# A change to a kernel

A Trainium2 kernel in raw Bass. Each change is traced through the code before it is run; then its result is given, and at the end why.

## The inputs

From the reference program:

~~~python
kernel_name = 'mk_adaln_d1_jaxref_r2_3463e7'
_drawn_inputs = setup_inputs
def setup_inputs(seed: int=0):
    np.random.seed(seed)
    _w = jnp.asarray
    def _L0_attn_setup():
        import jax, jax.numpy as jnp
        import numpy as np
        D_MODEL = 512
        N_HEAD = 16
        SEG = 128
        HEAD_DIM = D_MODEL // N_HEAD
        SCALE = 1.0 / HEAD_DIM ** 0.5
        key = jax.random.key(seed)
        ks = jax.random.split(key, 9)
        B, L, D = (4, 2048, D_MODEL)
        s = 1.0 / np.sqrt(D)
        x = jax.random.normal(ks[0], (B, L, D), dtype=jnp.float32)
        Wq = jax.random.uniform(ks[1], (D, D), jnp.float32, -s, s)
        bq = jax.random.uniform(ks[2], (D,), jnp.float32, -s, s)
        Wk = jax.random.uniform(ks[3], (D, D), jnp.float32, -s, s)
        bk = jax.random.uniform(ks[4], (D,), jnp.float32, -s, s)
        Wv = jax.random.uniform(ks[5], (D, D), jnp.float32, -s, s)
        bv = jax.random.uniform(ks[6], (D,), jnp.float32, -s, s)
        Wo = jax.random.uniform(ks[7], (D, D), jnp.float32, -s, s)
        bo = jax.random.uniform(ks[8], (D,), jnp.float32, -s, s)
        return {'x': x, 'Wq': Wq, 'bq': bq, 'Wk': Wk, 'bk': bk, 'Wv': Wv, 'bv': bv, 'Wo': Wo, 'bo': bo}
    _L0_attn_in = _L0_attn_setup()
    def _L0_ffn_setup():
        import jax, jax.numpy as jnp
        import numpy as np
        B, S, D, H, E = (8, 1024, 512, 2048, 16)
        key = jax.random.key(seed)
        ks = jax.random.split(key, 4)
        sd = 1.0 / np.sqrt(D).astype(np.float32)
        sh = 1.0 / np.sqrt(H).astype(np.float32)
        return {'x': jax.random.normal(ks[0], (B, S, D), jnp.float32), 'Wg': jax.random.normal(ks[1], (D, E), jnp.float32) * sd, 'bg': jnp.zeros((E,), jnp.float32), 'W1': jax.random.normal(ks[2], (E, D, H), jnp.float32) * sd, 'b1': jnp.zeros((E, H), jnp.float32), 'W2': jax.random.normal(ks[3], (E, H, D), jnp.float32) * sh, 'b2': jnp.zeros((E, D), jnp.float32)}
    _L0_ffn_in = _L0_ffn_setup()
    _L0_c = _w((lambda *s: np.random.randn(*s).astype(np.float32) * 0.05)(4, 512))
    _L0_wmod = _w((lambda *s: np.random.randn(*s).astype(np.float32) * 0.05)(512, 6 * 512) * 512 ** (-0.5))
    _d = {'L0_attn_x': _L0_attn_in['x'], 'L0_attn_Wq': _L0_attn_in['Wq'], 'L0_attn_bq': _L0_attn_in['bq'], 'L0_attn_Wk': _L0_attn_in['Wk'], 'L0_attn_bk': _L0_attn_in['bk'], 'L0_attn_Wv': _L0_attn_in['Wv'], 'L0_attn_bv': _L0_attn_in['bv'], 'L0_attn_Wo': _L0_attn_in['Wo'], 'L0_attn_bo': _L0_attn_in['bo'], 'L0_ffn_Wg': _L0_ffn_in['Wg'], 'L0_ffn_bg': _L0_ffn_in['bg'], 'L0_ffn_W1': _L0_ffn_in['W1'], 'L0_ffn_b1': _L0_ffn_in['b1'], 'L0_ffn_W2': _L0_ffn_in['W2'], 'L0_ffn_b2': _L0_ffn_in['b2'], 'L0_c': _L0_c, 'L0_wmod': _L0_wmod}
    _x0 = _d['L0_attn_x']
    _d['L0_attn_x'] = jax.random.normal(jax.random.fold_in(jax.random.key(seed), 1), (4, 2048, 512), dtype=_x0.dtype)
    del _x0
    return _d
def setup_inputs(seed=0):
    import zlib
    import numpy as np
    out = dict(_drawn_inputs(seed))
    spreads = {'L0_ffn_bg': (0.0, 0.466), 'L0_ffn_b1': (0.0, 0.8), 'L0_ffn_b2': (0.0, 0.8)}
    factors = {'L0_attn_bq': 25.503, 'L0_attn_bk': 64.0, 'L0_attn_bv': 6.748, 'L0_attn_bo': 7.74}
    for name, (base, spread) in spreads.items():
        noise = np.random.default_rng([zlib.crc32(name.encode()), seed]).standard_normal(out[name].shape)
        drawn = base * np.exp(spread * noise) if base else spread * noise
        out[name] = jnp.asarray(drawn.astype(out[name].dtype))
    for name, factor in factors.items():
        out[name] = (out[name] * factor).astype(out[name].dtype)
    return out
~~~

## The kernel

This version passes the check below. Parts that the changes do not touch are left out, as marked.

~~~python
from contextlib import ExitStack
import concourse.bass as bass
from concourse import mybir
F32 = mybir.dt.float32
F32R = mybir.dt.float32r
BF16 = mybir.dt.bfloat16
I32 = mybir.dt.int32
ACT = mybir.ActivationFunctionType
ALU = mybir.AluOpType
AX_X = mybir.AxisListType.X
P = 128
GS = 4
ROWS = GS * P
# ... lines 14 to 20 left out
SA, CA, GA, SB, CB, GB, VC = range(7)
class Group:
    def __init__(self, half, par):
        self.half, self.par, self.n = half, par, half * 2 + par
    def plus(self, k):
        q = self.par + k
        return Group(self.half + q // 2, q % 2)
def build_block(nc, x, wq, bq, wk, bk, wv, bv, wo, bo, wg, bg, w1, b1, w2, b2, cond, wmod, out):
    NBATCH, L, D = x.shape
    T = NBATCH * L
    KC = D // P
    NG = T // ROWS
# ... lines 33 to 35 left out
    H = w1.shape[2]
# ... lines 37 to 39 left out
    HC = HB // P
    assert D == 512 and ROWS == 512 and CAP == ROWS and KC == 4 and HC == 4 and NSEG == 64 and NB % 2 == 0
    x_rows = x.rearrange("b l d -> (b l) d")
    out_rows = out.rearrange("b l d -> (b l) d")
    mod_dram = nc.dram_tensor("mod_rows", (NBATCH, 7, D), F32, kind="Internal").ap()
    qc_dram = nc.dram_tensor("query_consts", (NBATCH, 1), F32, kind="Internal").ap()
# ... lines 46 to 74 left out
    ident = keep("ident", [P, P], F32)
# ... lines 76 to 105 left out
    sb_col, cb_col = sc_t, bk_cols
    q_const = keep("q_const", [P, 4], F32)
# ... lines 108 to 117 left out
    first_sel, first_pick, tile_no, slot_no, place, first_key, first_tab, first_f = over(
# ... lines 119 to 127 left out
    xr = over(r_xr, ("xr0", full, F32), ("xr1", full, F32))
    gt, = over(r_gt, ("gt", full, F32))
    u_hi, u_lo = over(r_u, ("u_hi", full, F32R), ("u_lo", full, F32R))
    h2 = over(r_h2, ("h2_0", full, F32), ("h2_1", full, F32))
    h2t, = over(r_h2t, ("h2t", full, F32))
# ... lines 133 to 136 left out
    ga_tab, cb_tab, sb_tab, vc_tab = over(r_tab, *((f"{k}_tab", batch_rows, F32) for k in ("ga", "cb", "sb", "vc")))
# ... lines 138 to 149 left out
    modr, sc_rows = over(r_h2, ("modr", [NBATCH, 7, D], F32), ("sc_rows", [NBATCH, D], F32))
# ... lines 151 to 162 left out
    raw = over(r_raw0, ("raw0", full, F32)) + over(r_xa, ("raw1", full, F32), ("raw2", full, F32)) \
        + over(r_ht, ("raw3", full, F32))
    w1_hi, w1_lo, w2_hi, w2_lo = [None] * 2, [None] * 2, [None] * 2, [None] * 2
    w1_hi[0], w1_lo[0] = over(r_m, ("w1_hi0", full, F32R), ("w1_lo0", full, F32R))
    w1_hi[1], w1_lo[1] = over(r_v, ("w1_hi1", full, F32R), ("w1_lo1", full, F32R))
# ... lines 168 to 170 left out
    xh, = over(r_gt, ("xh", full, F32))
# ... lines 172 to 182 left out
    banks = [stack.enter_context(nc.psum_tensor(f"bank{i}", [P, 512], F32)) for i in range(8)]
    big, (t1_last, pt_bank, lg_bank, pos_bank) = banks[:4], banks[4:]
    s_bank = big[3]
    y_bank, h_bank = banks[:4], banks[4:]
    def sem(name):
        return stack.enter_context(nc.semaphore(name))
# ... lines 189 to 192 left out
    cond_in, bias_in, wv_in, wo_in, summ_in = (sem(f"{k}_in") for k in ("cond", "bias", "wv", "wo", "summ"))
    wqk_in = [sem(f"wqk_in{k}") for k in range(KC)]
    wm_in = [sem(f"wm_in{i}") for i in range(6)]
    wg_in, bg_in, bo_in, bqk_in, b1_in = (sem(f"{k}_in") for k in ("wg", "bg", "bo", "bqk", "b1"))
    pro_full, pro_evac = sem("pro_full"), sem("pro_evac")
# ... lines 198 to 204 stand in the diff
    gsum_masked, gsum_negb, gsum_exp, gsum_prob = (sem(f"gsum_{k}") for k in ("masked", "negb", "exp", "prob"))
    g_gated, g_stored, table_cleared = (sem(k) for k in ("g_gated", "g_stored", "table_cleared"))
    x_in = [sem(f"x_in{i}") for i in range(2)]
    xr_in = [sem(f"xr_in{i}") for i in range(2)]
    xr_summed = [sem(f"xr_summed{i}") for i in range(2)]
    ln1_step, ln1_ready, ln1_rstd, xn_done = (sem(k) for k in ("ln1_step", "ln1_ready", "ln1_rstd", "xn_done"))
    t1_full, ht_full, ht_split, qc_raw, qc_ready = (sem(k) for k in (
        "t1_full", "ht_full", "ht_split", "qc_raw", "qc_ready"))
    gt_full, gt_done, u_full, u_hi_done, u_split = (sem(k) for k in (
        "gt_full", "gt_done", "u_full", "u_hi_done", "u_split"))
    s_full, mx_step, negb_ready, exp_done, prec_ready, prob_ready = (sem(k) for k in (
        "s_full", "mx_step", "negb_ready", "exp_done", "prec_ready", "prob_ready"))
    pt_full, pt_hi_done, pt_split, av_full, av_taken = (sem(k) for k in (
        "pt_full", "pt_hi_done", "pt_split", "av_full", "av_taken"))
    x2_ready, ln2_step, ln2_ready, ln2_rstd, xn2_done, h2_ready = (sem(k) for k in (
        "x2_ready", "ln2_step", "ln2_ready", "ln2_rstd", "xn2_done", "h2_ready"))
    x2_stored = [sem(f"x2_stored{i}") for i in range(2)]
    shift_stored = [sem(f"shift_stored{i}") for i in range(2)]
    h2_stored = [sem(f"h2_stored{i}") for i in range(2)]
    h2t_full, h2t_done, parts_full, parts_out, lg_full = (sem(k) for k in (
        "h2t_full", "h2t_done", "parts_full", "parts_out", "lg_full"))
# ... lines 226 to 231 left out
    w1_in = [sem(f"w1_in{i}") for i in range(2)]
    w2_in = [sem(f"w2_in{i}") for i in range(2)]
    w1_hi_done, w1_hi_half, w1_split, w2_hi_done, w2_split = (sem(k) for k in (
        "w1_hi_done", "w1_hi_half", "w1_split", "w2_hi_done", "w2_split"))
    first_in, xh_cleared = sem("first_in"), sem("xh_cleared")
    first_step, first_ready, first_full = (sem(k) for k in ("first_step", "first_ready", "first_full"))
    rows_cleared, xo_in, b2_in = sem("rows_cleared"), sem("xo_in"), sem("b2_in")
    xh_in = [sem(f"xh_in{j}") for j in range(GS)]
# ... lines 240 to 253 left out
    def batch_of(g):
        return g.n // GPB
    def group_rows(rows, g):
        return rows[bass.ds(g.n * ROWS, ROWS), :].rearrange("(s p) d -> p s d", p=P)
# ... lines 258 to 269 left out
    Z3, Z2, Z1, Z = (Group(NG // 2 - 2 + q // 2, q % 2) for q in range(4))
# ... lines 271 to 284 left out
    @block.sync
    def _(sp):
        def w_rows(w):
# ... lines 288 to 293 stand in the diff
        sp.dma_start(sc_rows[:], cond).then_inc(cond_in, 16)
        for i, b in enumerate((bq, bk, bv)):
            sp.dma_start(bias_rows[KC * i:KC * (i + 1), :], b.rearrange("(c p) -> c p", p=P)).then_inc(bias_in, 16)
# ... lines 297 to 303 left out
        load_x(Group(0, 0))
        for i, b in enumerate((bq, bk)):
            sp.dma_start(bqk[:, i, :], b.rearrange("(a d) -> a d", a=1).to_broadcast([NBATCH, D])).then_inc(bqk_in, 16)
        sp.dma_start(g_x[:], x_rows.rearrange("(n p) d -> n p d", p=P)[:, 0, :]).then_inc(summ_in, 16)
        sp.dma_start(bo_row[:], bo.rearrange("(a d) -> a d", a=1)).then_inc(bo_in, 16)
        sp.dma_start(bg_bc[:], bg.rearrange("(a d) -> a d", a=1).to_broadcast([P, E])).then_inc(bg_in, 16)
# ... lines 310 to 313 left out
        sp.wait_ge(init_made, 2)
        sp.dma_start(table_dram.rearrange("(p a) c -> p a c", p=P), table_init[:]).then_inc(table_cleared, 16)
        sp.wait_ge(pro_full, FIRST4 + 1)
# ... lines 317 to 325 stand in the diff
            seg = slice(b * (NSEG // NBATCH), (b + 1) * (NSEG // NBATCH))
            sp.dma_start(g_b[seg, :], mod_dram[b:b + 1, VC, :].to_broadcast([NSEG // NBATCH, D])).then_inc(vcg_in, 16)
            sp.dma_start(q_const_g[seg, :], qc_dram[b:b + 1, :].to_broadcast([NSEG // NBATCH, 1])).then_inc(vcg_in, 16)
        sp.dma_start(vc_tab[:], spread(VC, P)).then_inc(tab_in, 16)
# ... lines 330 to 340 stand in the diff
        sp.dma_start(cb_tab[:], spread(CB, P)).then_inc(late_tab_in, 16)
        sp.wait_ge(table_cleared, 16)
        sp.dma_start(sb_tab[:], spread(SB, P)).then_inc(late_tab_in, 16)
        def iteration(i, cur, prev, load2):
            if cur:
                if not isinstance(i.n, int) or i.n >= 2:
# ... lines 347 to 358 stand in the diff
            if prev:
                g = i.plus(-1)
                sp.wait_ge(x2_ready, 4 * g.n + 4)
                sp.dma_start(group_rows(out_rows, g), xr[g.par][:]).then_inc(x2_stored[g.par], 16)
        iteration(Group(0, 0), True, False, True)
        iteration(Group(0, 1), True, True, True)
        with sp.Fori(1, NG // 2 - 1) as half:
            for par in range(2):
                iteration(Group(half, par), True, True, True)
        def load_w1(n, par):
            sp.dma_start(raw[2 * par][:], w1_block(n)).then_inc(w1_in[par], 16)
        def load_w2(n, par):
            sp.dma_start(raw[2 * par + 1][:], w2_block(n)).then_inc(w2_in[par], 16)
# ... lines 372 to 380 left out
        for n in range(NG - 2, NG):
            iteration(Group(n // 2, n % 2), True, True, False)
        sp.wait_ge(s_full, NG)
        sp.wait_ge(qc_raw, 4 * NG)
# ... lines 385 to 388 left out
        for par in range(2):
            sp.wait_ge(scattered[par], 16 * GS * (NG // 2 - 1))
        sp.wait_ge(u_full, 4 * NG)
        slots = table_dram.rearrange("(e p j) c -> p e j c", p=P, j=GS)
        sp.dma_start(first_tab[:], slots[:, 0, :, :]).then_inc(first_in, 16)
        for par in range(2):
            sp.wait_ge(scattered[par], 16 * GS * (NG // 2))
        sp.dma_start(table[:], slots).then_inc(table_in, 16)
        sp.dma_start(b2_bc[:], b2[0:1, :].to_broadcast([P, D])).then_inc(b2_in, 16)
        def expert(e, first, last):
            for b in range(NB):
# ... lines 400 to 406 left out
                if b == 1 and not first:
                    sp.wait_ge(y_taken, 4 * e)
                    stand_alone(sp, sp_passed)
                    sp.dma_start(b2_bc[:], b2[bass.ds(e, 1), :].to_broadcast([P, D])).then_inc(b2_in, 16)
# ... lines 411 to 414 left out
        for par in range(2):
            sp.wait_ge(x2_stored[par], 16 * (NG // 2))
# ... lines 417 to 419 left out
    def _(pe):
# ... lines 421 to 500 left out
        def g_tile(g, j):
# ... lines 502 to 506 left out
            last.then_inc(gt_full, 1)
# ... lines 508 to 588 left out
        def attend(g, s):
            split3(pe, big[s][:, :], pt_hi[:, s, :], pt_lo[:, s, :], u_hi[:, s, :], u_lo[:, s, :], True, True) \
                .then_inc(av_full, 1)
        def values(s):
# ... lines 593 to 595 left out
            last.then_inc(u_full, 1)
        def router(g):
            pe.wait_ge(h2t_done, 4 * g.n + 4)
# ... lines 599 to 602 left out
        def scores(g, bank):
# ... lines 604 to 608 left out
            last.then_inc(s_full, 1)
        def keep_busy(times, bank):
            for _ in range(times):
                pe.matmul(bank[:, :], ident[:], ga_tab[:, 0, :], start=True, stop=True)
        def last_turns():
            scores(Z, t1_last)
            router(Z2)
            for s in range(GS):
                pe.wait_ge(av_taken, 4 * Z1.n + s + 1)
                values(s)
                if s == 0:
                    pe.wait_ge(parts_out, Z2.n + 1)
                    turn_parts()
                elif s == 1:
                    ranks(Z2)
                elif s == 2:
                    pe.wait_ge(lg_step, Z2.n + 1)
                    pe.wait_ge(prob_ready, Z.n + 1)
                    turn_probs()
            pe.wait_ge(pt_split, Z.n + 1)
            for s in range(GS):
                pe.wait_ge(u_split, 4 * Z.n + s + 1)
# ... lines 631 to 637 stand in the diff
            router(Z1)
            pe.wait_ge(parts_out, Z1.n + 1)
            turn_parts()
            def first_slots(which):
                pe.wait_ge(first_ready, which + 1)
                for s in range(GS):
                    last = pe.matmul(t1_last[:, 0:GS], first_sel[:, which, s, :], first_pick[:, which, s, :],
                                     start=(which == 0 and s == 0), stop=(which == 1 and s == GS - 1))
                if which == 1:
                    last.then_inc(first_full, 1)
            for s in range(GS):
                if s == GS - 1:
                    ranks(Z1)
                pe.wait_ge(xn2_done, 4 * Z.n + s + 1)
                for k in range(KC):
                    last = pe.transpose(big[k][:, chunk(s)], h2[Z.par][:, s, chunk(k)], ident[:])
                    if s == GS - 1:
                        last.then_inc(h2t_full, 1)
            keep_busy(3, lg_bank)
            router(Z)
            pe.wait_ge(parts_out, Z.n + 1)
            pe.wait_ge(lg_step, Z1.n + 1)
# ... lines 660 to 663 left out
        def iteration(i, cur, prev, prev2, nxt, prev3, last_turn=False):
# ... lines 665 to 678 left out
            if prev2:
                pe.wait_ge(h2_ready, 4 * p2.n + 4)
                for k in range(KC):
# ... lines 682 to 687 left out
                    last.then_inc(h2t_full, 1)
            if prev3:
                ranks(i.plus(-3))
            if g_tiles:
                if prev2:
                    pe.wait_ge(h2t_done, 4 * p2.n + 1)
# ... lines 694 to 697 left out
            if g_tiles:
                if prev2:
                    pe.wait_ge(h2t_done, 4 * p2.n + 2)
# ... lines 701 to 703 left out
            if prev:
                pe.wait_ge(u_split, 4 * p1.n + 4)
                pe.wait_ge(pt_split, p1.n + 1)
                if prev2:
                    pe.wait_ge(h2t_done, 4 * p2.n + 4)
# ... lines 709 to 713 left out
            if cur:
                for s in range(GS):
                    if prev:
                        pe.wait_ge(av_taken, 4 * p1.n + s + 1)
# ... lines 718 to 757 left out
        def gathered_transpose(e, rows):
            wait_past(pe, relu_done, 4 * NB * e)
            def tile(j):
                pe.wait_ge(xh_in[j], 16 * (e + 1))
# ... lines 762 to 819 left out
        def expert(e):
            rows = rows_of(e)
            rows_before = rows_of(e - 1)
            with pe.Fori(0, NB // 2) as half:
                n = NB * e + 2 * half
                hidden(n, half, 0, e, rows)
                with pe.If(half > 0):
# ... lines 827 to 829 left out
                hidden(n + 1, half, 1, e, rows)
                with pe.If(half > 0):
# ... lines 832 to 835 left out
            with pe.If(e < E - 1):
                gathered_transpose(e + 1, rows_of(e + 1))
        pe.wait_ge(pos_full, NG)
# ... lines 839 to 845 stand in the diff
            expert(e)
        results(E - 1, NB - 1, rows_of(E - 1))
    @block.scalar
    def _(act):
        def copy_out(q, dst, src, scale=1.0):
            act.wait_ge(pro_full, q + 1)
            act.activation(dst, src, ACT.Copy, scale=scale).then_inc(pro_evac, 1)
        act.wait_ge(cond_in, 16)
        act.activation(sc_tmp[:], sc_rows[:], ACT.Exp, scale=-1.0).then_inc(sc_step, 1)
        act.wait_ge(wv_in, 16)
        for k in range(KC):
            act.activation(wv_hi[:, k, :], wv_s[:, k, :], ACT.Copy).then_inc(wv_hi_done, 1)
# ... lines 858 to 861 left out
        act.activation(bias_col[:], pro_bank(BCOL)[:, 0:3 * KC], ACT.Copy)
        act.wait_ge(init_made, DVE_MADE)
        act.activation(bv_pad[:, :, 0], pro_bank(BCOL)[:, 2 * KC:3 * KC], ACT.Copy)
        act.activation(bk_cols[:], pro_bank(BCOL)[:, KC:2 * KC].unsqueeze(2).to_broadcast([P, KC, NBATCH]),
                       ACT.Copy).then_inc(pro_evac, 1)
# ... lines 867 to 869 left out
        act.activation(modr[:, VC, :], quadrant(FIRST4, 1, NBATCH), ACT.Copy)
        act.activation(modr[:, SA, :], quadrant(FIRST4, 2, NBATCH), ACT.Copy)
        act.activation(modr[:, CA, :], quadrant(FIRST4, 3, NBATCH), ACT.Copy)
# ... lines 873 to 878 left out
        act.activation(g_a[:], g_x[:], ACT.Identity, bias=NR2[0:NSEG, 0:1], scale=RS2[0:NSEG, 0:1]).then_inc(gsum_xn, 1)
        def modulate(g):
            for k in range(KC):
                act.wait_ge(t1_full, 4 * g.n + k + 1)
                act.wait_ge(pro_evac, MCOL + 1)
                for rows in (ht_hi, ht[g.par]):
                    ins = act.activation(rows[:, k, :], t1_bank(g, k)[:, :], ACT.Identity,
                                         bias=mod_col[:, 0, k, bass.ds(batch_of(g), 1)],
                                         scale=mod_col[:, 1, k, bass.ds(batch_of(g), 1)])
                ins.then_inc(ht_full, 1)
        def empty_u(g, s):
            act.wait_ge(u_full, 4 * g.n + s + 1)
            act.activation(u_hi[:, s, :], big[s][:, :], ACT.Copy).then_inc(u_hi_done, 1)
        def add_u(g, j):
            act.wait_ge(gt_full, 4 * g.n + j + 1)
            act.activation(gt[:, j, :], big[j][:, :], ACT.Identity, bias=u_col[:, j:j + 1]).then_inc(gt_done, 1)
# ... lines 895 to 908 left out
        for k in range(KC):
            ins = act.activation(gg_t[:, k, :], pro_bank(GGT)[:, k * NSEG:(k + 1) * NSEG], ACT.Identity,
                                 bias=u_col[:, k:k + 1])
# ... lines 912 to 915 left out
        act.activation(pg[:, 0:NSEG], sg[:], ACT.Exp, bias=NEGB[0:NSEG, 0:1], scale=SCALE,
# ... lines 917 to 919 left out
        act.activation(cb_col[:].rearrange("p k b -> p (k b)"), pro_bank(SCOL)[:, KC * NBATCH:2 * KC * NBATCH], ACT.Copy)
        copy_out(SCOL, sb_col[:].rearrange("p k b -> p (k b)"), pro_bank(SCOL)[:, 0:KC * NBATCH])
        copy_out(PGT, pg_t[:], pro_bank(PGT)[0:NSEG, 0:NSEG])
        empty_u(Group(0, 0), 0)
        empty_u(Group(0, 0), 1)
        copy_out(GAROW, g_b[:], pro_bank(GAROW)[0:NSEG, :])
        copy_out(TG, g_a[:], pro_bank(TG)[0:NSEG, :])
        def exps(g, bank):
            act.wait_ge(negb_ready, g.n + 1)
            for s in range(GS):
                act.activation(prob[:, s, :], bank[:, chunk(s)], ACT.Exp, bias=NEGB[:, s:s + 1], scale=SCALE,
# ... lines 931 to 934 left out
        def empty_parts(g):
            act.wait_ge(parts_full, g.n + 1)
            act.activation(logit_parts[:], lg_bank[:, :], ACT.Copy).then_inc(parts_out, 1)
        def probs_high(g):
            act.wait_ge(pt_full, g.n + 1)
            act.activation(pt_hi[:].rearrange("p s t -> p (s t)"), pt_bank[:, :], ACT.Copy).then_inc(pt_hi_done, 1)
# ... lines 941 to 976 stand in the diff
            normalise2(Z, 3)
            router_exp(Z1)
            for k in range(KC):
                act.wait_ge(h2t_full, 4 * Z.n + k + 1)
                act.activation(h2t[:, k, :], big[k][:, :], ACT.Identity,
                               bias=sb_col[:, k, batch_of(Z):batch_of(Z) + 1],
                               scale=cb_col[:, k, batch_of(Z):batch_of(Z) + 1]).then_inc(h2t_done, 1)
            empty_parts(Z)
            router_exp(Z)
        def iteration(i, cur, prev, prev2, nxt, prev3, last_turn=False):
            n = i.n
            p1, p2 = i.plus(-1), i.plus(-2)
            g_tiles = cur and not (isinstance(n, int) and n == 0)
# ... lines 990 to 996 left out
            if prev2:
                for k in range(KC):
                    act.wait_ge(h2t_full, 4 * p2.n + k + 1)
                    act.activation(h2t[:, k, :], big[(k + 2) % 4][:, :], ACT.Identity,
                                   bias=sb_col[:, k, bass.ds(batch_of(p2), 1)]).then_inc(h2t_done, 1)
# ... lines 1002 to 1035 left out
        def w2_high(n, e, b):
            act.wait_ge(w2_in[b % 2], 16 * (NB // 2 * e + b // 2 + 1))
            results_done(act, e, b)
            act.activation(w2_hi[b % 2][:], raw[2 * (b % 2) + 1][:], ACT.Copy).then_inc(w2_hi_done, 1)
        def w1_high(n, e, b):
            act.wait_ge(w1_in[b % 2], 16 * (NB // 2 * e + b // 2 + 1))
            wait_past(act, h1_full, 4 * n - 4)
            act.activation(w1_hi[b % 2][:, W1_ACT, :], raw[2 * (b % 2)][:, W1_ACT, :], ACT.Copy).then_inc(w1_hi_half, 1)
        def relu(e, b, j):
# ... lines 1045 to 1050 left out
            bias = b1_col[:, bass.ds(e * (H // P) + b * HC + j, 1)]
            act.activation(h1_hi[b % 2][:, j, :], h_bank[j][:, :], ACT.Relu, bias=bias)
            act.activation(h1_f[:, j, :], h_bank[j][:, :], ACT.Relu, bias=bias).then_inc(relu_done, 1)
# ... lines 1054 to 1059 left out
        def rows_high(e):
            for k in range(KC):
                act.wait_ge(bt_full, 4 * e + k + 1)
                act.activation(bt_hi[:, k, :], h_bank[k][:, :], ACT.Copy).then_inc(bt_hi_done, 1)
# ... lines 1064 to 1086 left out
    def _(dve):
# ... lines 1088 to 1099 left out
        dve.tensor_scalar(sc_tmp[:], sc_tmp[:], 1.0, None, ALU.add).then_inc(sc_step, 1)
# ... lines 1101 to 1115 left out
        def layer_stats(g, rows, step, ready, per_step, st, mvt, ve, mn, used, parts=P, segs=GS):
# ... lines 1117 to 1124 left out
            dve.tensor_scalar(ve[0:parts, 0:segs], mvt[0:parts, 0:segs, 1], EPS, None, ALU.add).then_inc(ready, 1)
            dve.tensor_scalar(mn[0:parts, 0:segs], mvt[0:parts, 0:segs, 0], -1.0, None, ALU.mult).then_inc(ready, 1)
        def stats1(g):
            dve.wait_ge(x_in[g.par], 16 * (g.half + 1))
# ... lines 1129 to 1156 left out
        dve.tensor_tensor(modr[:, VC, :], modr[:, VC, :], modr[:, CA, :], ALU.mult).then_inc(mod_fixed, 1)
# ... lines 1158 to 1166 left out
        def query_row(g, s):
            wait_past(dve, qc_raw, 4 * g.n + s)
            dve.scalar_tensor_tensor(out=qc_junk[:], in0=xa[g.par][:, s, :], scalar=1.0,
                                     in1=vc_tab[:, bass.ds(batch_of(g), 1), :].rearrange("p b d -> p (b d)"),
                                     op0=ALU.mult, op1=ALU.mult, accum_out=QRAW[:, s:s + 1]).then_inc(qc_raw, 1)
        def query_const(g):
            dve.wait_ge(qc_raw, 4 * g.n + 4)
# ... lines 1174 to 1190 left out
        dve.tensor_tensor(hg, hg, each_summary(0), ALU.add).then_inc(hg_step, 1)
        dve.wait_ge(gsum_xn, 1)
        dve.wait_ge(vcg_in, 32 * NBATCH)
        dve.scalar_tensor_tensor(out=g_c[:], in0=g_a[:], scalar=1.0, in1=g_b[:], op0=ALU.mult, op1=ALU.mult,
                                 accum_out=q_const[0:NSEG, 3:4]).then_inc(gsum_step, 1)
# ... lines 1196 to 1212 left out
        dve.scalar_tensor_tensor(out=MXC[0:NSEG, 0:1], in0=MX[0:NSEG, 0:1], scalar=SCALE, in1=q_const[0:NSEG, 3:4],
                                 op0=ALU.mult, op1=ALU.add).then_inc(gsum_step, 1)
        dve.wait_ge(gsum_step, 6)
        dve.tensor_tensor(NEGB[0:NSEG, 0:1], q_const[0:NSEG, 3:4], MXC[0:NSEG, 0:1], ALU.subtract).then_inc(gsum_negb, 1)
# ... lines 1217 to 1222 left out
        dve.tensor_tensor(brow[0:1, :], brow[0:1, :], bo_row[:], ALU.add).then_inc(brow_ready, 1)
# ... lines 1224 to 1229 left out
        def route_logits(g):
# ... lines 1231 to 1233 left out
            dve.tensor_reduce(lg[:], parts[:, :, 0:E, :], AX_X, ALU.add).then_inc(lg_step, 1)
            dve.wait_ge(lg_step, g.n + 1)
            dve.tensor_tensor(lg[:], lg[:], bg_bc[:].unsqueeze(1).to_broadcast(tok4), ALU.add).then_inc(route, 1)
# ... lines 1237 to 1239 left out
            dve.tensor_tensor(lg_d[:], lg[:], LG_MX.unsqueeze(2).to_broadcast(tok4), ALU.subtract).then_inc(route, 1)
            dve.wait_ge(route, r + 3)
            dve.scalar_tensor_tensor(out=lg_v[:], in0=lg_d[:], scalar=0.0, in1=eidx[:], op0=ALU.is_ge,
                                     op1=ALU.mult).then_inc(route, 1)
            dve.wait_ge(route, r + 4)
            dve.tensor_reduce(V_MIN, lg_v[:], AX_X, ALU.min).then_inc(route, 1)
            dve.wait_ge(route, r + 5)
# ... lines 1247 to 1253 stand in the diff
            dve.wait_ge(route, RT * g.n + 12)
            dve.scalar_tensor_tensor(out=part, in0=TILE, scalar=-float(P), in1=RANK, op0=ALU.mult, op1=ALU.add) \
                .then_inc(first_step, 1)
            dve.tensor_tensor(pick, TILE.unsqueeze(2).to_broadcast([P, GS, GS]), tile_no[:], ALU.is_equal) \
                .then_inc(first_step, 1)
            dve.wait_ge(first_step, f + 1)
            dve.scalar_tensor_tensor(out=key, in0=V_MIN, scalar=float(KEY_STEP), in1=part, op0=ALU.mult, op1=ALU.add) \
                .then_inc(first_step, 1)
            dve.wait_ge(first_step, f + 2)
            dve.tensor_tensor(pick, pick, place[:, GS * which:GS * which + GS].unsqueeze(2).to_broadcast([P, GS, GS]),
                              ALU.mult).then_inc(first_step, 1)
            dve.wait_ge(first_step, f + 4)
# ... lines 1266 to 1271 stand in the diff
            dve.tensor_scalar(shift, found, 0.0, float(Z1.n * ROWS - 1 - NO_TOKEN), ALU.is_gt, ALU.mult) \
                .then_inc(first_step, 1)
            dve.wait_ge(first_step, FIRST_TAB)
            dve.tensor_tensor(total, found, first_f[:, 0, :], ALU.add).then_inc(first_step, 1)
            dve.wait_ge(first_step, FIRST_TAB + 2)
            dve.tensor_tensor(tok_h[:], shift, total, ALU.add).then_inc(tok_h_ready, 1)
        def route_slots(g, which=None):
            r = RT * g.n
            dve.wait_ge(pos_full, g.n + 1)
            dve.wait_ge(route, r + 6)
            dve.tensor_tensor(lg_r[:], pos_bank[:, 0:GS * E].rearrange("p (s e) -> p s e", e=E), onehot[:], ALU.mult) \
                .then_inc(route, 1)
            dve.wait_ge(route, r + 7)
            dve.reduce_sum(RANK, lg_r[:], AX_X).then_inc(route, 1)
            dve.wait_ge(route, r + 8)
            dve.tensor_scalar(OVER, RANK, float(CAP), float(NO_TOKEN), ALU.is_ge, ALU.mult).then_inc(route, 1)
            dve.tensor_tensor(over_tile[:], RANK.unsqueeze(2).to_broadcast([P, GS, GS - 1]), tile_ends[:], ALU.is_ge) \
                .then_inc(route, 1)
            dve.wait_ge(route, r + 9)
            dve.scalar_tensor_tensor(out=SLOT_A, in0=RANK, scalar=float(GS), in1=OVER, op0=ALU.mult, op1=ALU.add) \
                .then_inc(route, 1)
            dve.wait_ge(route, r + 10)
            dve.reduce_sum(TILE, over_tile[:], AX_X).then_inc(route, 1)
            if which is not None:
                first_rows(g, which)
            dve.wait_ge(route, r + 11)
            dve.scalar_tensor_tensor(out=SLOT_B, in0=V_MIN, scalar=float(CAP), in1=SLOT_A, op0=ALU.mult, op1=ALU.add) \
                .then_inc(route, 1)
            dve.wait_ge(route, r + 13)
            dve.scalar_tensor_tensor(out=SLOT_A, in0=TILE, scalar=1.0 - GS * P, in1=SLOT_B, op0=ALU.mult, op1=ALU.add) \
                .then_inc(route, 1)
            dve.wait_ge(route, r + 14)
            wait_past(dve, scattered[g.par], 16 * GS * g.half)
            dve.tensor_scalar(slot_i[g.par][:], SLOT_A, float(E * CAP), None, ALU.add).then_inc(route, 1)
            dve.tensor_reduce(osum[:], onehot[:].rearrange("p s e -> p e s"), AX_X, ALU.add).then_inc(route, 1)
            dve.wait_ge(route, r + 16)
            dve.tensor_tensor(count[:], count[:], osum[:], ALU.add).then_inc(route, 1)
            if which == 1:
                first_index()
            dve.wait_ge(route_exp, g.n + 1)
            dve.reduce_sum(LG_SUM, lg_e[:], AX_X).then_inc(route, 1)
            dve.wait_ge(route, r + 18)
            dve.reciprocal(pay[g.par][:, :, 1].bitcast(F32), LG_SUM).then_inc(route, 1)
            dve.tensor_copy(pay[g.par][:, :, 0], tokids[:, bass.ds(g.n * GS, GS)]).then_inc(route, 1)
        def largest(g, bank):
            dve.wait_ge(s_full, g.n + 1)
# ... lines 1318 to 1320 left out
            dve.scalar_tensor_tensor(out=MXC, in0=MX, scalar=SCALE, in1=QCS2[g.par], op0=ALU.mult, op1=ALU.add) \
# ... lines 1322 to 1324 left out
        def probabilities(g):
# ... lines 1326 to 1328 left out
            dve.tensor_tensor(prob[:], prob[:], PREC.unsqueeze(2).to_broadcast([P, GS, P]), ALU.mult) \
                .then_inc(prob_ready, 1)
        def probs_low(g):
            dve.wait_ge(pt_hi_done, g.n + 1)
            dve.tensor_tensor(pt_lo[:].rearrange("p s t -> p (s t)"), pt_bank[:, :],
                              pt_hi[:].rearrange("p s t -> p (s t)").bitcast(F32), ALU.subtract).then_inc(pt_split, 1)
        def residual(g, s):
            dve.wait_ge(av_full, 4 * g.n + s + 1)
            dve.tensor_tensor(h2[g.par][:, s, :], big[s][:, :],
                              ga_tab[:, bass.ds(batch_of(g), 1), :].rearrange("p b d -> p (b d)"), ALU.mult) \
                .then_inc(av_taken, 1)
            dve.wait_ge(av_taken, 4 * g.n + s + 1)
            dve.tensor_tensor(xr[g.par][:, s, :], xr[g.par][:, s, :], h2[g.par][:, s, :], ALU.add) \
                .then_inc(x2_ready, 1)
        def values_low(g, s):
# ... lines 1344 to 1349 stand in the diff
                .then_inc(h2_ready, 1)
        def last_turns():
# ... lines 1352 to 1372 stand in the diff
            route_logits(Z1)
# ... lines 1374 to 1381 stand in the diff
            n = i.n
            p1, p2, p3 = i.plus(-1), i.plus(-2), i.plus(-3)
            if prev:
# ... lines 1385 to 1391 left out
            if prev3:
                route_slots(p3)
            if prev:
                probs_low(p1)
# ... lines 1396 to 1400 left out
            if prev:
                if isinstance(n, int) and n == 1:
                    dve.wait_ge(late_tab_in, 48)
                if not isinstance(n, int) or n >= 3:
                    dve.wait_ge(h2_stored[p1.par], 16 * p1.half)
                dve.wait_ge(xr_summed[p1.par], 16 * (p1.half + 1))
                for s in range(GS):
                    residual(p1, s)
                dve.wait_ge(x2_ready, 4 * p1.n + 4)
# ... lines 1410 to 1422 left out
        def split_w1(n, e, b):
            dve.wait_ge(w1_in[b % 2], 16 * (NB // 2 * e + b // 2 + 1))
            wait_past(dve, h1_full, 4 * n - 4)
            dve.tensor_copy(w1_hi[b % 2][:, W1_DVE, :], raw[2 * (b % 2)][:, W1_DVE, :]).then_inc(w1_hi_done, 1)
            dve.wait_ge(w1_hi_done, n + 1)
# ... lines 1428 to 1458 left out
        def result_rows(e):
            for i in range(GS):
# ... lines 1461 to 1465 left out
                dve.tensor_tensor(yo[:, j, :], y_bank[j][:, :], b2_bc[:], ALU.add).then_inc(y_taken, 1)
        def last_rows(e):
# ... lines 1468 to 1473 left out
            for j in range(GS):
                dve.wait_ge(bias_step, j + 1)
                dve.tensor_tensor(xo[:, j, :], xo[:, j, :], yo[:, j, :], ALU.add).then_inc(bias_step, 1)
            for i in range(GS):
                q, j = 4 * e + i, GS - 1 - i
                dve.wait_ge(bias_step, 2 * GS)
                dve.wait_ge(y_full, q + 1)
                dve.tensor_tensor(yo[:, j, :], y_bank[j][:, :], gb_rows[:, j, :], ALU.mult).then_inc(y_scaled, 1)
                dve.wait_ge(y_scaled, q + 1)
# ... lines 1483 to 1489 stand in the diff
        tok = table[:].rearrange("p e j c -> p (e j) c")
        def expert_tables():
            dve.wait_ge(table_in, 16)
# ... lines 1493 to 1495 left out
            for b in range(2, NBATCH + 1):
                dve.wait_ge(index_step, b)
                dve.scalar_tensor_tensor(out=batch_f[:, b - 1, :], in0=tok_f[:], scalar=float(L * b),
                                         in1=batch_f[:, b - 2, :], op0=ALU.is_ge, op1=ALU.add).then_inc(index_step, 1)
            dve.wait_ge(index_step, NBATCH + 1)
            dve.tensor_scalar(gb_index[:], batch_f[:, NBATCH - 1, :], 7.0, float(GB), ALU.mult, ALU.add) \
# ... lines 1502 to 1505 left out
        def next_index(e):
            for j in range(GS):
                dve.wait_ge(xh_in[j], 16 * (e + 1))
# ... lines 1509 to 1546 left out
    def _(pool):
        pool.memset(ident[:], 0.0).then_inc(ident_made, 1)
# ... lines 1549 to 1576 left out
        def normalise1(g):
# ... lines 1578 to 1580 left out
            for s in range(GS):
                pool.tensor_scalar(xa[g.par][:, s, :], xa[g.par][:, s, :], RS1[:, s:s + 1], NR1[:, s:s + 1], ALU.mult,
                                   ALU.add).then_inc(xn_done, 1)
# ... lines 1584 to 1595 left out
        def scatter(g):
            pool.wait_ge(route, RT * g.n + RT)
            stand_alone(pool, pool_passed)
            for s in range(GS):
                pool.indirect_dma_start(out=table_dram, out_offset=bass.IndirectOffsetOnAxis(slot_i[g.par][:, s:s + 1], 0),
                                        in_=pay[g.par][:, s, :], in_offset=None, bounds_check=E * CAP - 1,
                                        oob_is_err=False).then_inc(scattered[g.par], 16)
        def gather(rows, source, tokens, done, n=T):
            for j in range(GS - 1, -1, -1):
                pool.indirect_dma_start(out=rows[:, j, :], out_offset=None, in_=source,
                                        in_offset=bass.IndirectOffsetOnAxis(tokens[:, j:j + 1], 0), bounds_check=n - 1,
                                        oob_is_err=False).then_inc(done[j] if isinstance(done, list) else done, 16)
        def gather_h(e):
# ... lines 1609 to 1611 left out
            gather(xh, h2_dram, tok_h, xh_in)
        def store_h2(g, rows=None):
            pool.wait_ge(h2_ready, 4 * g.n + 4)
            pool.wait_ge(shift_stored[g.par], 16 * (g.half + 1))
            stand_alone(pool, pool_passed)
# ... lines 1617 to 1623 stand in the diff
            pool.iota(tile_no[:], pattern=[[0, GS], [1, GS]], base=0, channel_multiplier=0,
                      allow_small_or_imprecise_dtypes=True).then_inc(made, 1)
            pool.iota(place[:], pattern=[[P, 2 * GS]], base=1, channel_multiplier=1,
                      allow_small_or_imprecise_dtypes=True).then_inc(made, 1)
            for lo in (0, 2):
                both = slice(lo, lo + 2)
                pool.wait_ge(ln2_ready, 2 * Z.n + lo + 2)
# ... lines 1631 to 1636 stand in the diff
            pool.wait_ge(xh_cleared, GS)
            gather_h(0)
            scatter(Z1)
            scatter(Z)
        def add_global(g):
            pool.wait_ge(xr_in[g.par], 16 * (g.half + 1))
            stand_alone(pool, pool_passed)
            part = global_dram[bass.ds(g.n * GS, GS), :].unsqueeze(0).to_broadcast([P, GS, D])
            pool.dma_start(xr[g.par][:], part, accum_op=ALU.add).then_inc(xr_summed[g.par], 16)
        def iteration(i, prev, nxt, prev3):
            p1 = i.plus(-1)
            b = batch_of(p1)
            if nxt:
                normalise1(i.plus(1))
            if prev3:
                scatter(i.plus(-3))
            if isinstance(i.n, int) and i.n == 0:
                pool.wait_ge(g_stored, 16)
            add_global(i)
            if prev:
                inverse_root(p1.n, ln2_ready, ln2_rstd, VE2, MN2, RS2, NR2)
                if isinstance(i.n, int) and i.n == 1:
# ... lines 1659 to 1682 left out
        def finish_rows(e):
            pool.wait_ge(xo_in, 16 * GS * (e + 1))
            for i in range(GS):
                q, j = 4 * e + i, GS - 1 - i
                if not (isinstance(e, int) and e == E - 1):
# ... lines 1688 to 1691 left out
                    pool.tensor_tensor(yo[:, j, :], yo[:, j, :], xo[:, j, :], ALU.add).then_inc(y_ready, 1)
# ... lines 1693 to 1697 left out
        for par in range(2):
            pool.wait_ge(x2_stored[par], 16 * (NG // 2))
# ... lines 1700 to 1729 left out
~~~

## The check

Each version is built for the chip and then run in the instruction-level simulator with its race detector on. The run must end, and the outputs must be finite and agree with the reference within bounds. A version can fail by a data race, a semaphore race, a deadlock, NaN or inf, wrong values, a read of memory that it has not written, or a refusal by the build. The simulator fills memory that was never written with NaN and refuses most reads of bytes that still belong to an earlier tile. The race detector takes semaphore waits and drains, with what follows from them, as order. Queue order serves between TensorE's matmuls and transposes, except in the row-tile case below; on another engine it does not order a compute instruction's write after an earlier compute instruction's read, whatever the distance. It also counts as data races, when nothing orders them, two engines on one PSUM bank and 32-partition quadrant, reads included; two matmuls from different row tiles of one tiling mode into one bank and quadrant; and two Pool instructions in which different Q7 cores both read or both write the same 16 partitions, the cores being counted from each operand's start partition. A wait on an engine's compute instruction covers its earlier compute instructions. Most reads of SBUF or PSUM bytes last written under another tensor's name are refused, padding included.

## Change 1, to the kernel above

~~~diff
--- before.py
+++ after.py
@@ -198,7 +198,8 @@
     sc_step = sem("sc_step")
     cast_made, split_made, wv_hi_done, hg_step = (sem(k) for k in ("cast_made", "split_made", "wv_hi_done", "hg_step"))
     fix_step, mod_fixed = sem("fix_step"), sem("mod_fixed")
-    vc_stored, mod_stored = sem("vc_stored"), sem("mod_stored")
+    mod_stored = sem("mod_stored")
+    u_scaled = sem("u_scaled")
     brow_ready = sem("brow_ready")
     vcg_in, tab_in, late_tab_in = sem("vcg_in"), sem("tab_in"), sem("late_tab_in")
     gsum_stats, gsum_rstd, gsum_xn, gsum_step = (sem(f"gsum_{k}") for k in ("stats", "rstd", "xn", "step"))
@@ -288,6 +289,8 @@
             return w.rearrange("(c p) n -> p c n", p=P)
         def load_x(g):
             sp.dma_start(xa[g.par][:], group_rows(x_rows, g)).then_inc(x_in[g.par], 16)
+        def load_xr(g):
+            sp.dma_start(xr[g.par][:], group_rows(x_rows, g)).then_inc(xr_in[g.par], 16)
         for k in range(KC):
             sp.dma_start(wk_s[:, k, :], wk[chunk(k), :]).then_inc(wqk_in[k], 16)
             sp.dma_start(wq_s[:, k, :], wq[chunk(k), :]).then_inc(wqk_in[k], 16)
@@ -317,9 +320,9 @@
         for m in (GA, SB, CB, GB):
             load_wmod(m)
         sp.wait_ge(mod_fixed, 1)
-        sp.dma_start(mod_dram[:, VC, :], modr[:, VC, :]).then_inc(vc_stored, 16)
-        sp.dma_start(qc_dram, q_const[0:NBATCH, 0:1]).then_inc(vc_stored, 16)
-        sp.wait_ge(vc_stored, 32)
+        sp.dma_start(mod_dram[:, VC, :], modr[:, VC, :]).then_inc(mod_stored, 16)
+        sp.dma_start(qc_dram, q_const[0:NBATCH, 0:1]).then_inc(mod_stored, 16)
+        sp.wait_ge(mod_stored, 32)
         def spread(row, n):
             return mod_dram[:, row, :].unsqueeze(0).to_broadcast([n, NBATCH, D])
         for b in range(NBATCH):
@@ -330,11 +333,15 @@
         sp.dma_start(qc_bc[:], qc_dram.rearrange("b a -> a b").to_broadcast([P, NBATCH])).then_inc(tab_in, 16)
         sp.wait_ge(pro_full, LATE4 + 1)
         load_x(Group(0, 1))
+        load_xr(Group(0, 0))
         sp.wait_ge(mod_fixed, 2)
         sp.dma_start(mod_dram[:, 0:VC, :], modr[:, 0:VC, :]).then_inc(mod_stored, 16)
+        sp.wait_ge(t1_full, 4)
+        sp.wait_ge(qc_raw, 4)
+        load_x(Group(1, 0))
         sp.wait_ge(g_gated, 1)
         sp.dma_start(global_dram, g_ga[:]).then_inc(g_stored, 16)
-        sp.wait_ge(mod_stored, 16)
+        sp.wait_ge(mod_stored, 48)
         sp.wait_ge(pro_evac, PRO_END)
         sp.dma_start(ga_tab[:], spread(GA, P)).then_inc(late_tab_in, 16)
         sp.wait_ge(g_stored, 16)
@@ -347,12 +354,13 @@
                     sp.wait_ge(xn2_done, 4 * i.n - 4)
                     stand_alone(sp, sp_passed)
                     sp.wait_ge(x2_stored[i.par], 16 * i.half)
-                sp.dma_start(xr[i.par][:], group_rows(x_rows, i)).then_inc(xr_in[i.par], 16)
+                if not isinstance(i.n, int) or i.n >= 1:
+                    load_xr(i)
                 if isinstance(i.n, int) and i.n == 0:
                     sp.wait_ge(late_tab_in, 48)
                 shift = sb_tab[:, bass.ds(batch_of(i), 1), :].to_broadcast([P, GS, D])
                 sp.dma_start(group_rows(h2_dram, i), shift).then_inc(shift_stored[i.par], 16)
-            if load2:
+            if load2 and (not isinstance(i.n, int) or i.n >= 1):
                 sp.wait_ge(t1_full, 4 * i.n + 4)
                 sp.wait_ge(qc_raw, 4 * i.n + 4)
                 load_x(i.plus(2))
@@ -631,7 +639,7 @@
                 attend(Z, s)
             pe.wait_ge(h2_ready, 4 * Z1.n + 4)
             for k in range(KC):
-                pe.wait_ge(av_taken, 4 * Z.n + k + 1)
+                pe.wait_ge(x2_ready, 4 * Z.n + k + 1)
                 for s in range(GS):
                     last = pe.transpose(big[k][:, chunk(s)], h2[Z1.par][:, s, chunk(k)], ident[:])
                 last.then_inc(h2t_full, 1)
@@ -839,7 +847,7 @@
         pe.wait_ge(route, RT * NG)
         pe.matmul(pos_bank[0:1, 0:E], ones[:, 0:1], count[:], start=True, stop=True).then_inc(count_full, 1)
         pe.wait_ge(rows_counted, 1)
-        keep_busy(14, y_bank[0])
+        keep_busy(4, y_bank[0])
         gathered_transpose(0, None)
         first_expert()
         with pe.Fori(1, E) as e:
@@ -941,36 +949,42 @@
         def normalise2(g, s):
             act.activation(h2[g.par][:, s, :], xr[g.par][:, s, :], ACT.Identity, bias=NR2[:, s:s + 1],
                            scale=RS2[:, s:s + 1]).then_inc(xn2_done, 1)
+        def empty_scaled(s):
+            act.wait_ge(u_scaled, s + 1)
+            act.activation(u_hi[:, s, :], big[s][:, :], ACT.Copy).then_inc(u_hi_done, 1)
+        def columns1(k):
+            act.wait_ge(h2t_full, 4 * Z1.n + k + 1)
+            act.activation(h2t[:, k, :], big[k][:, :], ACT.Identity,
+                           bias=sb_col[:, k, batch_of(Z1):batch_of(Z1) + 1]).then_inc(h2t_done, 1)
         def last_turns():
+            act.wait_ge(w1_in[0], 16)
+            act.wait_ge(gt_full, 4 * NG)
+            act.activation(w1_hi[0][:], raw[0][:], ACT.Copy).then_inc(w1_hi_done, 1)
             empty_parts(Z2)
+            act.wait_ge(s_full, NG)
+            for j in range(GS):
+                act.activation(xh[:, j, :].rearrange("p (a b) -> p a b", b=P),
+                               ident[:].unsqueeze(1).to_broadcast([P, KC, P]), ACT.Copy, scale=0.0) \
+                    .then_inc(xh_cleared, 1)
             exps(Z, t1_last)
             router_exp(Z2)
-            empty_u(Z, 0)
             act.wait_ge(ln2_rstd, 2 * Z1.n + 2)
             normalise2(Z1, 0)
             normalise2(Z1, 1)
-            empty_u(Z, 1)
+            empty_scaled(0)
+            empty_scaled(1)
             normalise2(Z1, 2)
+            probs_high(Z)
+            empty_scaled(2)
             normalise2(Z1, 3)
-            empty_u(Z, 2)
-            probs_high(Z)
-            empty_u(Z, 3)
-            act.wait_ge(w1_in[0], 16)
-            act.wait_ge(gt_full, 4 * NG)
-            act.activation(w1_hi[0][:], raw[0][:], ACT.Copy).then_inc(w1_hi_done, 1)
-            for k in range(KC):
-                act.wait_ge(h2t_full, 4 * Z1.n + k + 1)
-                act.activation(h2t[:, k, :], big[k][:, :], ACT.Identity,
-                               bias=sb_col[:, k, batch_of(Z1):batch_of(Z1) + 1]).then_inc(h2t_done, 1)
-                if k == 1:
-                    act.wait_ge(s_full, NG)
-                    for j in range(GS):
-                        act.activation(xh[:, j, :].rearrange("p (a b) -> p a b", b=P),
-                                       ident[:].unsqueeze(1).to_broadcast([P, KC, P]), ACT.Copy, scale=0.0) \
-                            .then_inc(xh_cleared, 1)
+            empty_scaled(3)
+            columns1(0)
+            columns1(1)
+            columns1(2)
             act.wait_ge(ln2_rstd, 2 * Z.n + 2)
             normalise2(Z, 0)
             normalise2(Z, 1)
+            columns1(3)
             empty_parts(Z1)
             act.wait_ge(ln2_rstd, 2 * Z.n + 4)
             normalise2(Z, 2)
@@ -1247,7 +1261,7 @@
             dve.tensor_tensor(onehot[:], lg_v[:], V_MIN.unsqueeze(2).to_broadcast(tok4), ALU.is_equal) \
                 .then_inc(route, 1)
         def first_rows(g, which):
-            f = 5 * which
+            f = 4 * which
             key, part = first_key[:, 2 * which, :], first_key[:, 2 * which + 1, :]
             pick = first_pick[:, which, :, :]
             dve.wait_ge(made, POOL_MADE + 3)
@@ -1266,6 +1280,8 @@
             dve.tensor_tensor(first_sel[:, which, :, :], slot_no[:].unsqueeze(1).to_broadcast([P, GS, P]),
                               key.unsqueeze(2).to_broadcast([P, GS, P]), ALU.is_equal).then_inc(first_ready, 1)
         def first_index():
+            dve.wait_ge(first_in, 16)
+            dve.tensor_copy(first_f[:, 0, :], first_tab[:, :, 0]).then_inc(first_step, 1)
             found = t1_last[:, 0:GS]
             shift, total = first_f[:, 1, :], first_f[:, 2, :]
             dve.wait_ge(first_full, 1)
@@ -1344,6 +1360,12 @@
             dve.wait_ge(u_hi_done, 4 * g.n + s + 1)
             dve.tensor_tensor(u_lo[:, s, :], big[s][:, :], u_hi[:, s, :].bitcast(F32), ALU.subtract) \
                 .then_inc(u_split, 1)
+        def scale_values(s):
+            dve.wait_ge(u_full, 4 * Z.n + s + 1)
+            dve.tensor_tensor(big[s][:, :], big[s][:, :], ga_tab[:, batch_of(Z), :], ALU.mult).then_inc(u_scaled, 1)
+        def last_residual(s):
+            dve.wait_ge(av_full, 4 * Z.n + s + 1)
+            dve.tensor_tensor(xr[Z.par][:, s, :], xr[Z.par][:, s, :], big[s][:, :], ALU.add).then_inc(x2_ready, 1)
         def scale_rows(s):
             dve.wait_ge(xn2_done, 4 * Z.n + s + 1)
             dve.tensor_tensor(xr[Z1.par][:, s, :], h2[Z.par][:, s, :], cb_tab[:, batch_of(Z), :], ALU.mult) \
@@ -1352,21 +1374,24 @@
             largest(Z, t1_last)
             route_logits(Z2)
             probabilities(Z)
+            scale_values(0)
+            scale_values(1)
             values_low(Z, 0)
             values_low(Z, 1)
+            scale_values(2)
+            probs_low(Z)
             values_low(Z, 2)
-            probs_low(Z)
-            route_slots(Z2)
+            scale_values(3)
+            dve.wait_ge(xr_summed[Z.par], 16 * (Z.half + 1))
+            last_residual(0)
             values_low(Z, 3)
-            dve.wait_ge(h2_stored[Z.par], 16 * Z.half)
-            dve.wait_ge(xr_summed[Z.par], 16 * (Z.half + 1))
-            residual(Z, 0)
-            residual(Z, 1)
+            last_residual(1)
             dve.wait_ge(xn2_done, 4 * Z.n)
             half_stats(Z, 0)
-            residual(Z, 2)
-            residual(Z, 3)
+            last_residual(2)
+            last_residual(3)
             half_stats(Z, 2)
+            route_slots(Z2)
             dve.wait_ge(x2_stored[Z1.par], 16 * (Z1.half + 1))
             scale_rows(0)
             scale_rows(1)
@@ -1374,8 +1399,6 @@
             scale_rows(2)
             scale_rows(3)
             route_slots(Z1, 0)
-            dve.wait_ge(first_in, 16)
-            dve.tensor_copy(first_f[:, 0, :], first_tab[:, :, 0]).then_inc(first_step, 1)
             route_logits(Z)
             route_slots(Z, 1)
         def iteration(i, cur, prev, prev2, nxt, prev3, last_turn=False):
@@ -1483,7 +1506,7 @@
                 dve.tensor_tensor(yo[:, j, :], yo[:, j, :], xo[:, j, :], ALU.add).then_inc(y_ready, 1)
         dve.wait_ge(count_full, 1)
         dve.tensor_copy(expert_rows[:, 0:E], pos_bank[0:1, 0:E]).then_inc(rows_counted, 1)
-        dve.wait_ge(xh_in[GS - 1], 16)
+        dve.wait_ge(xh_in[GS - 2], 16)
         dve.wait_ge(w1_hi_done, 1)
         dve.tensor_tensor(w1_lo[0][:], raw[0][:], w1_hi[0][:].bitcast(F32), ALU.subtract).then_inc(w1_split, 1)
         rows_low(0)
@@ -1617,7 +1640,6 @@
             rows = h2[g.par] if rows is None else rows
             pool.dma_start(group_rows(h2_dram, g), rows[:], accum_op=ALU.add).then_inc(h2_stored[g.par], 16)
         def last_turns():
-            scatter(Z2)
             pool.wait_ge(u_full, 4 * NG)
             pool.iota(slot_no[:], pattern=[[1, P]], base=-E * KEY_STEP, channel_multiplier=0,
                       allow_small_or_imprecise_dtypes=True).then_inc(made, 1)
@@ -1631,6 +1653,7 @@
                 pool.tensor_tensor(RS2[:, both], VE2[:, both], half_neg[:, both], ALU.pow).then_inc(ln2_rstd, 1)
                 pool.wait_ge(ln2_rstd, 2 * Z.n + lo + 1)
                 pool.tensor_tensor(NR2[:, both], MN2[:, both], RS2[:, both], ALU.mult).then_inc(ln2_rstd, 1)
+            scatter(Z2)
             store_h2(Z, xr[Z1.par])
             for par in range(2):
                 pool.wait_ge(h2_stored[par], 16 * (NG // 2))
~~~

### Trace

1. Hunks in order.
- Semaphores: `vc_stored` goes and `u_scaled` comes; `mod_stored` now takes three DMAs (waits at 32 and 48).
- SP: `load_xr(Group(0, 0))` and `load_x(Group(1, 0))` move into the prologue.
- PE: the Z1 transposes wait on `x2_ready` instead of `av_taken`; `keep_busy` drops from 14 to 4.
- ACT `last_turns`: the w1 copy and the xh clear move up, `empty_u(Z, s)` becomes `empty_scaled(s)`, and `columns1(3)` lands after `normalise2(Z, 1)`.
- DVE: `f = 4 * which`; the `first_f` copy moves into `first_index`; `scale_values` and `last_residual` replace `residual(Z, s)`; the wait on `h2_stored[Z.par]` is dropped; `route_slots(Z2)` moves down; one wait becomes `xh_in[GS - 2]`.
- Pool: `scatter(Z2)` moves after the inverse roots.

2. `mod_stored`. Two DMAs reach 32, SP waits for 32, and only then is the third issued, to 48. No partial completion of the third can fill the first wait, so the Trainium skill's warning (DMA engineering page) about two DMAs in flight on one semaphore is respected. The two of the first pair are waited on together.

3. Early loads. `load_x(Group(1, 0))` overwrites `xa[0]` after `t1_full` 4 and `qc_raw` 4, the same waits as the old place. Could SP hang there before `global_dram` is stored? Group 0's values are emptied by `empty_u(Group(0, 0), 0)` before `copy_out(GAROW, ...)` on ACT, so its T1 work does not need that store. VectorE's printed wait for the late tables is at `n == 1`. No cycle is visible. Group 2 is then skipped in iteration 0 by `i.n >= 1`, so it is loaded once; likewise `xr[0]`. What else lies in `r_xr` during the prologue is left out, so the earlier `xr[0]` write cannot be closed or faulted.

4. `first_step`. `first_rows(0)` makes 1 to 4, `first_rows(1)` makes 5 to 8 with f = 4, the copy makes 9, shift 10 and total 11. Before, the copy was 5 and the second call 6 to 9. The wait `FIRST_TAB + 2` must equal 11 in the passing code, so FIRST_TAB is 9, and `total` still waits for the copy. The counts agree.

5. `scale_values(s)` reads and writes `big[s]` in fp32 on VectorE with one PSUM input, which the PSUM page of the Trainium skill allows. The gate is per column of D, so P @ (U*ga) equals (P @ U)*ga. `ga_tab[:, 3, :]` is [128, 512]. ACT waits on `u_scaled`; `values_low` waits on `u_hi_done`; PE's `attend(Z, s)` waits on `u_split`; `last_residual` waits on `av_full`; the Z1 transposes into `big[k]` wait on `x2_ready` 4*15+k+1. Every engine change on those banks has its wait.

6. Do the new queue orders stall? ACT first waits for `w1_in[0]` and `gt_full` 64; nothing printed makes that load depend on `exps(Z)`, though its issue line is left out. PE needs `parts_out` (ACT `empty_parts(Z2)`), then `lg_step` and `prob_ready`, both before `scale_values` on DVE. `probs_high` needs `pt_full`, which follows `prob_ready`; `empty_scaled(2)` needs only `scale_values(2)`, ahead of `probs_low` on DVE. `last_residual(0)` needs `attend(Z, 0)`, whose `pt_split` and first `u_split` are earlier on DVE. `values_low(3)` follows, and only `attend(Z, 3)` needs it. `scatter(Z2)` waits on Pool for `ln2_ready` of Z, made by `half_stats` before `route_slots(Z2)`; SP's `first_in` needs that scatter, and DVE asks for it only in `first_index`. No cycle.

7. `columns1(3)` reads `big[3]` after `normalise2(Z, 0)` and `(Z, 1)` have raised `xn2_done`. Could PE's Z transposes write `big[3]` under that read? Ahead of them stands `router(Z1)`, whose `pe.wait_ge(h2t_done, 4 * g.n + 4)` covers k = 3. That holds the bank.

8. The dropped block: `dve.wait_ge(h2_stored[Z.par], 16 * Z.half)`. With NG = 16, Z is group 15, par 1, half 7; the wait asks for 112, seven stores from `h2[1]`, the last being group 13's (`store_h2`, which reads `rows = h2[g.par]`). `residual` needed it because it wrote `h2[1]`; `last_residual` no longer does. But who writes `h2[1]` next? ACT: `act.activation(h2[g.par][:, s, :], xr[g.par][:, s, :], ...)` in `normalise2(Z, 0)`. Formerly that write followed through `residual`, `half_stats`, `ln2_ready` and `ln2_rstd`, thus behind the DVE wait.

9. Is there another path from group 13's store to that write? `normalise2(Z, 0)` waits on `ln2_rstd` 2*15+2. Pool raises it after `ln2_ready` 2*Z.n+2, from `half_stats(Z, 0)`, which follows `last_residual(0)` and `(1)`, `xr_summed[1]` and `xn2_done` 60. `xr_summed[1]` counts `add_global`, another DMA. The steady-state line `dve.wait_ge(h2_stored[p1.par], 16 * p1.half)` last runs with p1 = 14, which is par 0; for par 1 its last run was p1 = 13 asking for 96, group 11's store. Pool's `pool.wait_ge(h2_stored[par], 16 * (NG // 2))` stands after the inverse roots and after `store_h2(Z, ...)`, too late. Pool having issued the store is not its completion; by the DMA page of the Trainium skill only the completion semaphore says that the DMA is finished. So the DMA read of `h2[1]` for group 13 and the ACT write for group 15 have no printed order. Part of Pool's and ACT's iteration bodies is left out; no printed line supplies one.

10. Remaining places. The xh clear keeps `s_full` NG before touching the gt region. `scale_rows` still waits for `x2_stored[Z1.par]`. The gather runs j = 3 down to 0, so `xh_in[2]` is a later gather than `xh_in[3]`; `rows_low` has its own inputs. `keep_busy` only changes timing. `av_taken` for Z has no printed waiter left.

11. Weighing. Counts, operand legality, bank handovers and queue orders hold where printed. The one gap is the lost `h2_stored[1]` wait: the store's source, still unconfirmed, is overwritten by `normalise2(Z, ...)`. In time the store probably finishes long before, so values would likely be right, but a detector that takes only semaphore order should report it. The forecast is a data race on `h2_1`, with a left-out wait as the main doubt.

Verdict before the run: it fails with a data race (chance of passing: 30 in 100).

### Result

The version passed the check. It also gave the right result on a Trainium2 chip.

## Why change 1 passed

A near version deadlocked:

~~~text
DeadlockException: Deadlock detected!
simulate(): machine quiescent with 28 timeline(s) still parked — deadlock:
  core 0 I-2501: parked on SemWait { wait: SyncWait { sync_type: semaphore, id: 225, ant_name: Some("first_ready"), wait_mode: sem_ge_imm, wait_value: Some(2), wait_reg: None }, receive_overhead_ns: 29 }
  core 0 I-404: parked on SemWait { wait: SyncWait { sync_type: semaphore, id: 202, ant_name: Some("scattered0"), wait_mode: sem_ge_imm, wait_value: Some(512), wait_reg: None }, receive_overhead_ns: 0 }
[cut]
~~~

From that version to this one:

~~~diff
--- before.py
+++ after.py
@@ -1262,5 +1262,5 @@
                 .then_inc(route, 1)
         def first_rows(g, which):
-            f = 5 * which
+            f = 4 * which
             key, part = first_key[:, 2 * which, :], first_key[:, 2 * which + 1, :]
             pick = first_pick[:, which, :, :]
~~~

The easiest place to break was the `first_step` count, because the change moves the `first_f` copy out from between the two `first_rows` calls into `first_index`. Each call makes four increments, so the first ends at 4 and the second at 8. With `f = 4 * which` the second call waits for 5, 6 and 8, all reachable. The copy then makes 9, the shift 10 and the total 11, which fits FIRST_TAB being 9; that value is inferred from the passing order, since its definition is not printed.

The near version kept `f = 5 * which`. Its waits were 6, 7 and 9, while nothing before the last wait could raise the semaphore past 8: the copy that once supplied the extra count now comes later on the same queue. VectorE therefore parks at `dve.wait_ge(first_step, f + 4)`; the printed part of the message does not name that wait. It does name `first_ready` waiting for 2, which is `first_slots(1)` on PE, whose increment stands just behind that wait. `scattered0` at 512 is 16 * 4 * 8, which includes `scatter(Z1)`, queued on Pool behind `gather_h(0)`; that gather likely needs `tok_h`. The rule, a wait that only an increment queued behind it could meet, comes from the code and the message.

The trace in hindsight. Step 9 went wrong, and step 11 built the forecast on it. From "no printed line supplies one" it concluded a missing order between group 13's store from `h2[1]` and `normalise2(Z, 0)`. It assumed that the removed `dve.wait_ge(h2_stored[Z.par], 16 * Z.half)` was the only order. The detector reported no race there, so it took the two accesses as ordered; which line does that is not shown, and the chip's right result does not prove an order. Step 9 also set `xr_summed[1]` aside too quickly as another DMA: the page it cites says that when a later descriptor on one engine's queue completes, an earlier one has finished reading, and `add_global(Z)` is issued from Pool like the store. If the left-out call puts group 13's store ahead of it, the wait on `xr_summed[Z.par]` likely orders that read before `normalise2(Z, 0)`.

Before the run, the printed code showed that `last_residual` no longer writes `h2`, so that wait no longer guarded a VectorE write to `h2[1]`, and that ACT's write still follows Pool's `ln2_rstd`. This made a race possible, not established, and did not justify 30.

Step 4 counted rightly but never set the second call's waits 5, 6 and 8 against the increments; `f + 4` = 8 is the comparison on which the case turns. The other counts hold on recount.

To carry over. When an increment is moved out from between two calls of a helper that counts on one semaphore, recompute the helper's base and compare each wait with the increments issued before it on that queue. A removed wait is a suspicion to weigh, not a race, while other ordering is not excluded.
